# A change to a kernel

A Trainium2 kernel in raw Bass. Each change is traced through the code before it is run; then its result is given, and at the end why.

## The inputs

From the reference program:

~~~python
kernel_name = 'mk_adj_ffn_d1_adj_r2_8df035'
_drawn_inputs = setup_inputs
def setup_inputs(seed: int=0):
    np.random.seed(seed)
    _w = jnp.asarray
    def _rec_inputs():
        import jax
        import jax.numpy as jnp
        _gk = jax.random.key(seed)
        x = 4.136e-05 + 0.9999 * jax.random.normal(jax.random.fold_in(_gk, 1), (4096, 256), jnp.float32)
        _a = jax.random.bernoulli(jax.random.fold_in(_gk, 2), 0.000488281, (4096, 4096))
        _a = jnp.logical_or(_a, jnp.swapaxes(_a, -1, -2))
        _a = jnp.logical_or(_a, jnp.eye(4096, dtype=bool))
        _af = _a.astype(jnp.float32)
        adj = _af
        return (x, adj)
    x, adj = _rec_inputs()
    def _L0_gnn_setup():
        import jax, jax.numpy as jnp
        import numpy as np
        N = 8192
        D_IN = 256
        D_OUT = 256
        AVG_DEG = 32.0
        key = jax.random.key(seed)
        k1, k2, k3, k4 = jax.random.split(key, 4)
        p = AVG_DEG / N
        adjacency = (jax.random.uniform(k1, (N, N)) < p).astype(jnp.float32)
        adjacency = jnp.maximum(adjacency, adjacency.T)
        node_degree = jnp.sum(adjacency, axis=1, keepdims=True) + 1.0
        x = jax.random.normal(k2, (N, D_IN), dtype=jnp.float32)
        W = jax.random.normal(k3, (D_IN, D_OUT), dtype=jnp.float32) * (1.0 / np.sqrt(D_IN))
        b = jax.random.normal(k4, (D_OUT,), dtype=jnp.float32) * 0.01
        return {'x': x, 'adjacency': adjacency, 'node_degree': node_degree, 'W': W, 'b': b}
    _L0_gnn_all = _L0_gnn_setup()
    _L0_gnn_in = {k: v for k, v in _L0_gnn_all.items() if k in ('W', 'b')}
    del _L0_gnn_all
    def _L0_ffn_setup():
        import jax, jax.numpy as jnp
        import numpy as np
        IN_DIM = 256
        HID = 512
        E = 16
        TOPK = 2
        key = jax.random.key(seed)
        ks = jax.random.split(key, 8)
        s = 0.02
        x = jax.random.normal(ks[0], (4, 1024, IN_DIM), dtype=jnp.float32)
        Wr = jax.random.normal(ks[1], (IN_DIM, E), dtype=jnp.float32) * s
        br = jnp.zeros((E,), dtype=jnp.float32)
        W1 = jax.random.normal(ks[2], (E, IN_DIM, HID), dtype=jnp.float32) * s
        b1 = jnp.zeros((E, HID), dtype=jnp.float32)
        W2 = jax.random.normal(ks[3], (E, HID, IN_DIM), dtype=jnp.float32) * s
        b2 = jnp.zeros((E, IN_DIM), dtype=jnp.float32)
        return {'x': x, 'Wr': Wr, 'br': br, 'W1': W1, 'b1': b1, 'W2': W2, 'b2': b2}
    _L0_ffn_all = _L0_ffn_setup()
    _L0_ffn_in = {k: v for k, v in _L0_ffn_all.items() if k in ('Wr', 'br', 'W1', 'b1', 'W2', 'b2')}
    del _L0_ffn_all
    return {'x': x, 'adj': adj, 'L0_gnn_W': _L0_gnn_in['W'], 'L0_gnn_b': _L0_gnn_in['b'], 'L0_ffn_Wr': _L0_ffn_in['Wr'], 'L0_ffn_br': _L0_ffn_in['br'], 'L0_ffn_W1': _L0_ffn_in['W1'], 'L0_ffn_b1': _L0_ffn_in['b1'], 'L0_ffn_W2': _L0_ffn_in['W2'], 'L0_ffn_b2': _L0_ffn_in['b2']}
def setup_inputs(seed=0):
    import zlib
    import numpy as np
    out = dict(_drawn_inputs(seed))
    spreads = {'L0_ffn_br': (0.0, 0.287), 'L0_ffn_b1': (0.0, 0.8), 'L0_ffn_b2': (0.0, 0.272)}
    factors = {'L0_gnn_b': 8.0}
    for name, (base, spread) in spreads.items():
        noise = np.random.default_rng([zlib.crc32(name.encode()), seed]).standard_normal(out[name].shape)
        drawn = base * np.exp(spread * noise) if base else spread * noise
        out[name] = jnp.asarray(drawn.astype(out[name].dtype))
    for name, factor in factors.items():
        out[name] = (out[name] * factor).astype(out[name].dtype)
    return out
~~~

## The kernel

This version passes the check below. Parts that the changes do not touch are left out, as marked.

~~~python
from contextlib import ExitStack
import numpy as np
import concourse.bass as bass
from concourse import mybir
ALU = mybir.AluOpType
ACT = mybir.ActivationFunctionType
AX_X = mybir.AxisListType.X
F32 = mybir.dt.float32
F16 = mybir.dt.float16
I32 = mybir.dt.int32
U32 = mybir.dt.uint32
P = 128
N = 4096
D = 256
E = 16
H = 512
TOPK = 2
T = N // P
DC = D // P
HC = H // P
CH = 4
CW = N // CH
JC = CW // P
CAST = 3
DEPTH = 3
SG = 2.0 ** 8
QUEUE = ((0, 1), (2, 3))
FIRST = 2
TURN = 2
Q = 4
PQ = P // Q
RUN = 4
WE = 2 * (DC * H + HC * D)
EARLY = E // 2
G = 2 * CH
GRAPH = 4
XC = CH
XT = T // XC
XS = (3, 3, 3, 6)
HW = D + 2
EPS = 1e-5
CAP = N
BLOCKS = N * TOPK // P + E - 1
U = 8
ROUNDS = (BLOCKS + U - 1) // U
LATE = 4
PLACES = E * CAP + P
RW = 272
SX = 2.0 ** 11
SW = 2.0 ** 8
SH = 2.0 ** 6
def build(nc, x, adj, gnn_W, gnn_b, Wr, br, W1, b1, W2, b2, out):
    ctx = ExitStack()
    def sb(name, shape, dt):
        return ctx.enter_context(nc.sbuf_tensor(name, shape, dt))
    def sem(name):
        return ctx.enter_context(nc.semaphore(name))
    rows = nc.dram_tensor("rows", (PLACES, RW), F32, kind="Internal").ap()
    wall = sb("wall", [P, EARLY * WE + 2 * T * D + T * (HW + D)], F16)
    xin = wall[:, EARLY * WE:EARLY * WE + 2 * T * D].bitcast(F32).rearrange("p (n d) -> p n d", d=D)
    xscaled = wall[:, 0:2 * T * D].bitcast(F32).rearrange("p (n d) -> p n d", d=D)
    xparts = wall[:, EARLY * WE + 2 * T * D:].rearrange("p (n w) -> p n w", w=HW + D)
    xh, xl = xparts[:, :, 0:HW], xparts[:, :, HW:HW + D]
    def w_at(e, which, part):
        return e * WE + (2 * which + part) * DC * H
    abuf = sb("abuf", [P, 2 * Q * CW], F32)
    arrived = abuf[:, :].rearrange("p (k a w) -> p k a w", k=2, a=Q)
    b1all = abuf[:, :]
    a16 = sb("a16", [P, 2, CW], F16)
    at_xg = sb("at_xg", [P, 2 * U * RW], F16)
    at = at_xg[:, 0:CH * CW].rearrange("p (c w) -> p c w", c=CH)
    wst = sb("wst", [P, 2, DC * H], F32)
    hg = [a16[:, k, :].bitcast(F32) for k in range(2)]
    feat = sb("feat", [P, 2, TOPK, RW], F32)
    xgT = feat[:, :, 0, 0:D].bitcast(F16)
    xseT = sb("xseT", [P, 2, D], F32)
    xs, eT = xseT[:, 0, :], xseT[:, 1, :]
    hh = xseT[:, :, :].bitcast(F16)
    wg = sb("wg", [P, 2, DC, D], F16)
# ... lines 80 to 98 left out
    before = sb("before", [P, P], F16)
# ... lines 100 to 105 left out
    xf = sb("xf", [P, D], F32)
# ... lines 107 to 116 left out
    x1 = orows[:, 0, :]
# ... lines 118 to 121 left out
    padi = sb("padi", [P, E], I32)
    base = [orows[:, 7 - k, :] for k in range(2)]
    deg = sb("deg", [P, 2], F32)
    bst = sb("bst", [P, 6], F32)
    mv = sb("mv", [P, 2], F32)
    vr = sb("vr", [P, 2], F32)
    lg = sb("lg", [P, E], F32)
    ex2 = sb("ex2", [P, 1], F32)
    p8 = sb("p8", [P, 8], F32)
    i8 = sb("i8", [P, 8], U32)
    sc = sb("sc", [P, 8], F32)
    i2 = sb("i2", [P, 2], F32)
    oh = sb("oh", [P, 2, 2, E], F32)
# ... lines 135 to 151 left out
    banks = [ctx.enter_context(nc.psum_tensor(f"bank{i}", [P, 512], F32)) for i in range(8)]
# ... lines 153 to 160 left out
    S = {}
    def ev(name):
        if name not in S:
            S[name] = sem(name)
        return S[name]
    def after(eng, name, t):
        eng.wait_ge(ev(name), t + 1)
    def passed(eng):
        eng.sem_inc(ev("passed"), 1)
    CONSTANTS = 13
    base_out = [sem(f"base_out{k}") for k in range(2)]
    x_in = [sem(f"x_in{c}") for c in range(XC)]
    a_in = [sem(f"a_in{k}") for k in range(2)]
    w_in = [sem(f"w_in{k}") for k in range(2)]
    w_late = [sem(f"w_late{k}") for k in range(2)]
    listed = [sem(f"listed{c}") for c in range(2)]
    xg_in = [sem(f"xg_in{c}") for c in range(U)]
    added = [sem(f"added{k}") for k in range(2)]
    def after_added(eng, q, r):
        n = q * (U // 2) + r // 2
        eng.wait_ge(added[r % 2], (n + 1) * 16)
    def landed(eng, sems, q, r):
        eng.wait_ge(sems[r], (q + 1) * 16)
    x_v = x.rearrange("(b n q h) d -> b q n (h d)", b=Q, q=PQ, h=2)
    adj_v = adj.rearrange("(a n i h) (b c) -> n h b i a c", a=Q, i=PQ, h=2, b=Q)
    out_v = out.rearrange("(a n i h) d -> n h a i d", a=Q, i=PQ, h=2)
    def load_adj(eng, i, k, b):
        eng.dma_start(arrived[b * PQ:(b + 1) * PQ, k % 2, :, :],
                      adj_v[bass.ds(pair(i, k), 1), k % 2, b, :, :, :].rearrange("n i a c -> i (n a) c"))\
           .then_inc(a_in[k % 2], 16)
    def load_x(eng, c, b):
        eng.dma_start(xin[b * PQ:(b + 1) * PQ, c * XT:(c + 1) * XT, :].rearrange("p (n h) d -> p n (h d)", h=2),
                      x_v[b][:, c * XT // 2:(c + 1) * XT // 2, :]).then_inc(x_in[c], 16)
    consts = [(wg_arrival, gnn_W.rearrange("(c p) n -> p c n", p=P)),
              (wr[:, :, :], Wr.rearrange("(c p) n -> p c n", p=P)),
              (b2s, b2),
              (gb, gnn_b.rearrange("(a d) -> a d", a=1).broadcast_to([P, D])),
              (brb[:, :], br.rearrange("(a d) -> a d", a=1).broadcast_to([P, E]))]
    def tile(i, k):
        return i * RUN + k
    def pair(i, k):
        return i * (RUN // 2) + k // 2
    def chunk(k, c, ahead):
        return k + (c + ahead) // CH, (c + ahead) % CH
    def over_tiles(eng, step):
        for k in range(RUN):
            step(0, k)
        with eng.Fori(1, T // RUN - 1) as i:
            for k in range(RUN):
                step(i, k)
        for k in range(RUN + DEPTH):
            step(T // RUN - 1, k)
    def is_(t, cond):
        return cond(t) if isinstance(t, int) else True
    def over_blocks(eng, step):
        for q in range(LATE):
            for r in range(U):
                step(q, r)
        with eng.Fori(LATE, ROUNDS - 1) as q:
            for r in range(U):
                step(q, r)
        for r in range(BLOCKS + 2 - U * (ROUNDS - 1)):
            step(ROUNDS - 1, r)
    def late(q, r):
        return (U * q + r) // 2 if isinstance(q, int) and r % 2 and U * q + r < 4 * (E - EARLY) else None
    def w_dram(e, which):
        return (W1, W2)[which][bass.ds(e, 1), :, :].rearrange("a (c p) n -> p (a c) n", p=P)
    def staged(slot, which):
        return wst[:, slot, :].rearrange("p (c n) -> p c n", c=(DC, HC)[which])
    def shift(q, r, k):
        return q + (r + k) // U, (r + k) % U
    def exists(q, r):
        return not isinstance(q, int) or 0 <= U * q + r < BLOCKS
    def blk(q, r):
        return q * U + r
    block = ctx.enter_context(nc.Block())
    @block.sync
    def _(sp):
        for c in range(XC):
            for b in QUEUE[0]:
                load_x(sp, c, b)
            if c in (0, 2):
                for b in QUEUE[0]:
                    load_adj(sp, 0, c // 2, b)
        for dst, src in consts[0:2]:
            sp.dma_start(dst, src).then_inc(ev("consts_in"), 16)
        for dst, src in consts[2:]:
            sp.dma_start(dst, src).then_inc(ev("consts_in"), 16)
        def store_base(i, k):
            after(sp, "base_made", tile(i, k))
            sp.dma_start(out_v[bass.ds(pair(i, k), 1), k % 2, :, :, :].rearrange("n a i d -> (n a) i d"), base[k % 2])\
              .then_inc(base_out[k % 2], 16)
        def load_b1():
            sp.wait_ge(ev("cast"), T * CH)
            b1_v = b1.rearrange("(c e) h -> c (e h)", c=CH).unsqueeze(1)
            n = E * H // CH
            for c in range(CH):
                sp.dma_start(b1all[:, c * n:(c + 1) * n], b1_v[c].broadcast_to([P, n])).then_inc(ev("b1_in"), 16)
        def step(i, k):
            t = tile(i, k)
            if is_(t, lambda t: 3 <= t < T + 3):
                store_base(i, k - 3)
            if is_(t, lambda t: t + 2 < T):
                sp.wait_ge(ev("cast"), t * CH + CH)
                for b in QUEUE[0]:
                    load_adj(sp, i, k + 2, b)
            if isinstance(t, int) and t == T:
                load_b1()
            if isinstance(t, int) and t == 0:
                sp.wait_ge(ev("b2_cut"), 1)
                after(sp, "b2_zeros", 0)
                sp.dma_start(b2hl[E:2 * E, :], b2l).then_inc(ev("b2_in"), 16)
            if k % 2 == 0 and is_(t, lambda t: t < T):
                which = k // 2
                if is_(i, lambda i: i >= 1):
                    sp.wait_ge(ev("w_cut"), i * 2 + which - 1)
                sp.dma_start(staged(which, which), w_dram(i, which)).then_inc(w_in[which], 16)
# ... lines 278 to 280 left out
        for odd in (0, 1):
            sp.wait_ge(listed[odd], 16 * TOPK * T // 2)
        sp.wait_ge(ev("multiplied"), T * CH)
        sp.wait_ge(ev("padded_first"), 16 * FIRST)
        def load_block(q, r):
            if not isinstance(q, int) or q > 0:
                after_added(sp, q - 1, r)
                passed(sp)
            row = sp.value_load(tab[0:1, bass.ds(blk(q, r), 1)], min_val=0, max_val=PLACES - P)
            pads = sp.value_load(pads_before[0:1, bass.ds(blk(q, r), 1)], min_val=16, max_val=16 * (E + 1 - FIRST))
            sp.wait_ge(ev("padded"), pads)
            passed(sp)
            sp.dma_start(xg[r], rows[bass.ds(row, P), :]).then_inc(xg_in[r], 16)
        def load_late(j):
            sp.wait_ge(ev("w_cut"), 2 * EARLY + (j - 1 if j >= 2 else 0))
            sp.dma_start(staged(j % 2, j % 2), w_dram(EARLY + j // 2, j % 2)).then_inc(w_late[j % 2], 16)
        AHEAD = 4
        def bstep(q, r):
            if late(q, r) is not None and late(q, r) + 2 < 2 * (E - EARLY):
                load_late(late(q, r) + 2)
            nxt = shift(q, r, AHEAD)
            if exists(*nxt):
                load_block(*nxt)
# ... lines 304 to 312 left out
        def pooled_T(s):
            after(pe, "pooled", s)
            for c in range(DC):
                mm = pe.transpose(ps_T[:, c * P:(c + 1) * P], pooled[:, c * P:(c + 1) * P], id32[:, :])
            mm.then_inc(ev("pooled_T"), 1)
# ... lines 318 to 329 left out
        def xf_T(r):
            after(pe, "xf_made", r)
            for c in range(DC):
                mm = pe.transpose(ps_X[:, c * P:(c + 1) * P], xf[:, c * P:(c + 1) * P], id32[:, :])
            mm.then_inc(ev("xf_T"), 1)
        def logits(r):
            after(pe, "xf_T_copied", r)
            if is_(r, lambda r: r >= 1):
                after(pe, "lg_made", r - 1)
            for c in range(DC):
                mm = pe.matmul(ps_S[:, 0:E], xfT[:, c * P:(c + 1) * P], wr[:, c, :], start=c == 0, stop=c == DC - 1)
            mm.then_inc(ev("logits"), 1)
        def rank(v, odd):
            after(pe, "mask_made", v)
            pe.matmul(ps_P[:, 0:E], before[:, :], msk[:, odd, :], start=False, stop=True, skip_group_check=True)\
              .then_inc(ev("ranked"), 1)
        def count(v, odd):
            after(pe, "place_read", v)
            pe.matmul(ps_P[:, 0:E], rest[:, :], msk[:, odd, :], start=False, stop=True, skip_group_check=True)\
              .then_inc(ev("counted"), 1)
        def own_rows(t, odd):
            for part in (xh[:, bass.ds(t, 1), 0:D], xl[:, bass.ds(t, 1), :]):
                pe.matmul(ps_acc[odd][:, 0:D], id16[:, :], part.rearrange("p n d -> p (n d)"), start=False, stop=False)
        def step(i, k):
            t, odd = tile(i, k), k % 2
            s, r, v = t - 1, t - 2, t - 3
            has_t = is_(t, lambda t: t < T)
            has_s = is_(s, lambda s: 0 <= s < T)
            has_r = is_(r, lambda r: 0 <= r < T)
            has_v = is_(v, lambda v: 0 <= v < T)
            for g in range(G):
                c, half = divmod(g, 2)
                if has_t and not half:
                    pe.wait_ge(ev("at_made"), t * CH + c + 1)
                    if c == 0 and is_(t, lambda t: t >= 2):
                        after(pe, "pooled", t - 2)
                    if isinstance(t, int) and t == 0:
                        after(pe, f"x_cut{c}", 0)
                if has_t:
                    for j in range(g * JC // 2, (g + 1) * JC // 2):
                        w = at[:, c, :].rearrange("p (n i h) -> p n h i", n=JC // 2, h=2)[:, j % JC // 2, j % 2, :]
                        both = [lambda: pe.matmul(ps_acc[odd][:, 0:D + 1], w, xh[:, j, 0:D + 1],
                                                  start=j == 0, stop=j == T - 1),
                                lambda: pe.matmul(ps_acc[odd][:, 0:D], w, xl[:, j, :], start=False, stop=False)]
                        if j == T - 1:
                            both.reverse()
                        for product in both:
                            mm = product()
                    if half:
                        mm.then_inc(ev("multiplied"), 1)
                if g == 0 and has_t:
                    own_rows(t, odd)
                if g == 1 and has_v:
                    rank(v, 1 - odd)
                if g == 2 and has_s:
                    pooled_T(s)
                if g == 3 and has_r:
                    xf_T(r)
                if g == 5 and has_s:
                    graph_out(s)
                if g == 5 and has_v:
                    count(v, 1 - odd)
                if g == 6 and has_r:
                    logits(r)
# ... lines 394 to 400 left out
        def tokens_T(q, r):
            landed(pe, xg_in, q, r)
            for c in range(2 * DC):
                mm = pe.transpose(q_x[r % 2][:, c * P:(c + 1) * P], xg16[r][:, c * P:(c + 1) * P], id16[:, :])
            mm.then_inc(ev("tokens_T"), 1)
        expert = {}
        def expert_of(q, r):
            return pe.value_load(tab[0:1, bass.ds(blk(q, r) + P, 1)], min_val=0, max_val=E - 1)
# ... lines 409 to 422 left out
        def hidden_T(q, r):
            after(pe, "gelued", blk(q, r))
            for c in range(HC):
                mm = pe.transpose(q_g[r % 2][:, c * P:(c + 1) * P], hg[r % 2][:, c * P:(c + 1) * P], id32[:, :])
            mm.then_inc(ev("hidden_T"), 1)
# ... lines 428 to 453 left out
        def bstep(q, r):
            prev, prev2, nxt = shift(q, r, -1), shift(q, r, -2), shift(q, r, 1)
            if exists(q, r):
                hidden(q, r)
            if exists(*nxt):
                tokens_T(*nxt)
            if exists(*prev):
                hidden_T(*prev)
            if exists(*prev2):
                expert_out(*prev2)
        over_blocks(pe, bstep)
    @block.scalar
    def _(act):
        def cast(i, k, c):
            n = tile(i, k) * CH + c
            act.wait_ge(a_in[k % 2], pair(i, k) * 16 * Q + 16 * Q)
            if is_(n, lambda n: n >= 2):
                act.wait_ge(ev("at_made"), n - 1)
            w = CW // CH
            act.activation(a16[:, c % 2, :].rearrange("p (a w) -> p a w", a=Q),
                           arrived[:, k % 2, :, c * w:(c + 1) * w], ACT.Copy).then_inc(ev("cast"), 1)
        def cut_high_weights(i, which):
            act.wait_ge(w_in[which], i * 16 + 16)
            n = DC * H
            act.activation(wall[:, bass.ds(w_at(i, which, 0), n)], wst[:, which, :], ACT.Copy, scale=SW)\
               .then_inc(ev("w_high"), 1)
        def high_pooled_T(s):
            after(act, "pooled_T", s)
            if is_(s, lambda s: s >= 1):
                after(act, "graph_out", s - 1)
            act.activation(eTh, ps_T[:, 0:D], ACT.Copy, scale=0.5).then_inc(ev("pooled_T_high"), 1)
        def copy_xf_T(r):
            after(act, "xf_T", r)
            if is_(r, lambda r: r >= 1):
                after(act, "logits", r - 1)
            act.activation(xfT, ps_X[:, 0:D], ACT.Copy).then_inc(ev("xf_T_copied"), 1)
        def relu(s):
            after(act, "graph_out", s)
            if is_(s, lambda s: s >= 1):
                after(act, "xf_made", s - 1)
                after(act, "base_made", s - 1)
            act.activation(x1, ps_Z[:, 0:D], ACT.Relu, scale=2.0 / (SX * SW)).then_inc(ev("relued"), 1)
        def high_part(i, k):
            s = tile(i, k)
            after(act, "xf_made", s)
            if is_(s, lambda s: s >= 2):
                act.wait_ge(listed[k % 2], pair(i, k) * 16 * TOPK)
            act.activation(parts[k % 2][:, 0, :, :], xf_twice, ACT.Copy)\
               .then_inc(ev("high_made"), 1)
        def scale_base(i, k):
            r = tile(i, k)
            if is_(r, lambda r: r >= 2):
                act.wait_ge(base_out[k % 2], pair(i, k) * 16)
            if isinstance(r, int) and r < 2:
                act.wait_ge(ev("b2_in"), 16)
            act.activation(base[k % 2], xf[:, :], ACT.Copy, scale=1.0 / SX).then_inc(ev("base_scaled"), 1)
        def exps(v):
            after(act, "top_l", v)
            if is_(v, lambda v: v >= 1):
                after(act, "weight_put", v - 1)
            act.activation(ex2[:, :], p8[:, 0:1], ACT.Exp, scale=-1.0, bias=p8[:, 1:2]).then_inc(ev("exps_made"), 1)
        def normalize_x(s):
            if is_(s, lambda s: s >= 1):
                after(act, "pooled", s - 1)
            act.activation(xs, xin[:, bass.ds(s, 1), :].rearrange("p n d -> p (n d)"), ACT.Identity,
                           scale=rstd[:, bass.ds(s, 1)], bias=shift0[:, bass.ds(s, 1)]).then_inc(ev("xs_made"), 1)
        def scale_x(c):
            after(act, "x_shift", c)
            for k in range(XS[c], XT):
                n = c * XT + k
                last = act.activation(xscaled[:, n, :], xin[:, n, :], ACT.Identity, scale=rstd[:, n:n + 1],
                                      bias=shift0[:, n:n + 1])
            last.then_inc(ev("x_scaled"), 1)
            after(act, "x_scaled", c)
            after(act, "x_scaled_v", c)
            act.activation(xh[:, c * XT:(c + 1) * XT, 0:D], xscaled[:, c * XT:(c + 1) * XT, :], ACT.Copy)\
               .then_inc(ev("xh_made"), 1)
        for c in range(XC):
            for b in QUEUE[1]:
                load_x(act, c, b)
            if c in (0, 2):
                for b in QUEUE[1]:
                    load_adj(act, 0, c // 2, b)
        def more_adj(i, k):
            act.wait_ge(ev("cast"), tile(i, k) * CH - CH)
            for b in QUEUE[1]:
                load_adj(act, i, k, b)
        cast(0, 0, 0)
        scale_x(0)
        cast(0, 0, 1)
        scale_x(1)
        cast(0, 0, 2)
        scale_x(2)
        cast(0, 0, 3)
        more_adj(0, 2)
        scale_x(3)
        act.wait_ge(ev("consts_in"), 16 * len(consts))
        act.activation(gbm[:, :], gb, ACT.Copy, scale=SG).then_inc(ev("gb_high"), 1)
        act.activation(wg[:, 0, :, :], wg_arrival, ACT.Copy, scale=SW).then_inc(ev("wg_high"), 1)
        after(act, "b2_zeros", 0)
        act.activation(b2hl[0:E, :], b2s, ACT.Copy, scale=SW).then_inc(ev("b2_high"), 1)
        def step(i, k):
            t = tile(i, k)
            s, r, v = t - 1, t - 2, t - 3
            has_s = is_(s, lambda s: 0 <= s < T)
            has_r = is_(r, lambda r: 0 <= r < T)
            has_v = is_(v, lambda v: 0 <= v < T)
            for g in range(G):
                if g % 2 == 0:
                    k2, c2 = chunk(k, g // 2, CAST)
                    if is_(tile(i, k2), lambda t2: t2 < T and (t2, c2) != (0, 3)):
                        cast(i, k2, c2)
                if g == 1 and has_v:
                    exps(v)
                if g == 1 and is_(t, lambda t: 1 <= t < T - 2):
                    more_adj(i, k + 2)
                if g == 3 and has_s:
                    high_pooled_T(s)
                if g == 2 and has_r:
                    high_part(i, k - 2)
                    scale_base(i, k - 2)
                if g == 4 and has_r:
                    copy_xf_T(r)
                if g == 5 and k % 2 == 1 and is_(t, lambda t: t < T):
                    if isinstance(t, int) and t == 1:
                        for c in range(XC):
                            after(act, f"x_cut{c}", 0)
                    cut_high_weights(i, k // 2)
                if g == 6 and has_s:
                    relu(s)
                if g == 7 and is_(t, lambda t: t < T):
                    normalize_x(t)
        over_tiles(act, step)
        after(act, "x1_made", T - 1)
        act.wait_ge(ev("multiplied"), T * CH)
        def cut_high_late(j):
            act.wait_ge(w_late[j % 2], j // 2 * 16 + 16)
            n = DC * H
            a = w_at(EARLY + j // 2, j % 2, 0)
            act.activation(wall[:, a:a + n], wst[:, j % 2, :], ACT.Copy, scale=SW).then_inc(ev("w_high"), 1)
        def gelu(q, r):
            after(act, "biased", blk(q, r))
            act.activation(hg[r % 2], hg[r % 2], ACT.Gelu).then_inc(ev("gelued"), 1)
        def cut_high(q, r):
            after(act, "hidden_T", blk(q, r))
            if not isinstance(q, int) or blk(q, r) >= 2:
                after(act, "expert_out", blk(q, r) - 2)
            act.activation(hh[:, r % 2, :], q_g[r % 2][:, :], ACT.Copy, scale=SH).then_inc(ev("high_cut"), 1)
        def bstep(q, r):
            prev = shift(q, r, -1)
            if exists(q, r):
                gelu(q, r)
            if exists(*prev):
                cut_high(*prev)
            if late(q, r) is not None:
                cut_high_late(late(q, r))
        over_blocks(act, bstep)
    @block.vector
    def _(dve):
        V = dve
        def stats(c):
# ... lines 615 to 622 left out
            V.tensor_tensor(dif8[:, :], m_e, m_o, ALU.subtract).then_inc(ev("dif"), 1)
            V.tensor_tensor(var8[:, c, :], v_e, v_o, ALU.add).then_inc(ev("var_sum"), 1)
            after(V, "mean_sum", c)
            V.tensor_scalar(minus[:, c * XT:(c + 1) * XT], mean[:, c * XT:(c + 1) * XT], -0.5, None, ALU.mult)\
# ... lines 627 to 634 left out
            V.scalar_tensor_tensor(out=var8[:, c, :], in0=dif8[:, :], scalar=D / 4.0, in1=var8[:, c, :],
                                   op0=ALU.mult, op1=ALU.add).then_inc(ev("var_made"), 1)
            after(V, "var_made", c)
            V.tensor_scalar(var8[:, c, :], var8[:, c, :], 1.0 / D, EPS, ALU.mult, ALU.add)\
             .then_inc(ev("var_eps"), 1)
            after(V, "var_eps", c)
            V.tensor_scalar(var8[:, c, :], var8[:, c, :], SX ** -2, None, ALU.mult).then_inc(ev("var_ready"), 1)
        def low_x(eng, c):
            after(eng, "xh_made", c)
            eng.tensor_tensor(xl[:, c * XT:(c + 1) * XT, :], xscaled[:, c * XT:(c + 1) * XT, :], xh[:, c * XT:(c + 1) * XT, 0:D], ALU.subtract)\
               .then_inc(ev(f"x_cut{c}"), 1)
        V.memset(b2hl[:, :], 0.0).then_inc(ev("b2_zeros"), 1)
        V.memset(gb_ones[:, :], SX * SW / 2.0 / SG / (P // 2)).then_inc(ev("gb_ones"), 1)
        V.memset(xh[:, :, D:D + 2], 1.0).then_inc(ev("ones_made"), 1)
        def transpose_chunk(i, k, c):
            n = tile(i, k) * CH + c
            after(V, "cast", n)
            if is_(n, lambda n: n >= CH):
                V.wait_ge(ev("multiplied"), n - CH + 1)
            V.transpose(at[:, c, :].bitcast(I32).rearrange("p (n a i) -> p a n i", a=Q, i=PQ),
                        a16[:, c % 2, :].bitcast(I32).rearrange("p (a n q) -> p a n q", a=Q, q=PQ))\
             .then_inc(ev("at_made"), 1)
        def scale_some(c):
            after(V, "rstd_made", c)
            after(V, "mean_made", c)
            for k in range(XS[c]):
                n = c * XT + k
                last = V.tensor_scalar(xscaled[:, n, :], xin[:, n, :], mean[:, n:n + 1], rstd[:, n:n + 1],
                                       ALU.subtract, ALU.mult)
            last.then_inc(ev("x_scaled_v"), 1)
# ... lines 665 to 676 left out
        V.scalar_tensor_tensor(out=wg[:, 1, :, :], in0=wg_arrival, scalar=SW, in1=wg[:, 0, :, :],
                               op0=ALU.mult, op1=ALU.subtract).then_inc(ev("wg_cut"), 1)
        after(V, "gb_high", 0)
        V.scalar_tensor_tensor(out=gbm[P // 2:P, :], in0=gb[P // 2:P, :], scalar=SG, in1=gbm[P // 2:P, :],
                               op0=ALU.mult, op1=ALU.subtract).then_inc(ev("gb_cut"), 1)
        after(V, "b2_high", 0)
        V.scalar_tensor_tensor(out=b2l, in0=b2s, scalar=SW, in1=b2hl[0:E, :],
                               op0=ALU.mult, op1=ALU.subtract).then_inc(ev("b2_cut"), 1)
        def pool_x(s, odd):
            V.wait_ge(ev("multiplied"), s * CH + CH)
            V.tensor_scalar(deg[:, 0:1], ps_acc[odd][:, D:D + 1], 1.0, None, ALU.max).then_inc(ev("degree"), 1)
            after(V, "degree", s)
            V.reciprocal(deg[:, 1:2], deg[:, 0:1]).then_inc(ev("dinv"), 1)
            after(V, "xs_made", s)
            if is_(s, lambda s: s >= 1):
                after(V, "pooled_T", s - 1)
            after(V, "dinv", s)
            V.scalar_tensor_tensor(out=pooled[:, :], in0=ps_acc[odd][:, 0:D], scalar=deg[:, 1:2], in1=xs,
                                   op0=ALU.mult, op1=ALU.add).then_inc(ev("pooled"), 1)
        def low_pooled_T(s):
            after(V, "pooled_T_high", s)
            V.scalar_tensor_tensor(out=eTl, in0=ps_T[:, 0:D], scalar=0.5, in1=eTh,
                                   op0=ALU.mult, op1=ALU.subtract).then_inc(ev("pooled_T_low"), 1)
        def cut_low_weights(i, which):
            after(V, "w_high", i * 2 + which)
            n = DC * H
            V.scalar_tensor_tensor(out=wall[:, bass.ds(w_at(i, which, 1), n)], in0=wst[:, which, :], scalar=SW,
                                   in1=wall[:, bass.ds(w_at(i, which, 0), n)],
                                   op0=ALU.mult, op1=ALU.subtract).then_inc(ev("w_cut"), 1)
        def graph_add(s):
            after(V, "relued", s)
            V.tensor_tensor(x1, x1, xin[:, bass.ds(s, 1), :].rearrange("p n d -> p (n d)"), ALU.add)\
             .then_inc(ev("x1_made"), 1)
            after(V, "x1_made", s)
            V.bn_stats(bst[:, :], x1).then_inc(ev("x1_stats"), 1)
            after(V, "x1_stats", s)
            passed(V)
            V.bn_aggr(mv[:, :], bst[:, :]).then_inc(ev("x1_aggr"), 1)
            after(V, "x1_aggr", s)
            V.tensor_scalar(vr[:, 0:1], mv[:, 1:2], EPS, SX ** -2, ALU.add, ALU.mult).then_inc(ev("x1_var"), 1)
        def norm_x1(s):
            after(V, "x1_rstd", s)
            if is_(s, lambda s: s >= 1):
                after(V, "xf_T", s - 1)
                after(V, "low_made", s - 1)
                after(V, "base_scaled", s - 1)
            V.tensor_scalar(xf[:, :], x1, mv[:, 0:1], vr[:, 1:2], ALU.subtract, ALU.mult)\
             .then_inc(ev("xf_made"), 1)
        def top2(i, k):
            r, odd = tile(i, k), k % 2
            after(V, "logits", r)
            V.scalar_tensor_tensor(out=lg[:, :], in0=ps_S[:, 0:E], scalar=1.0 / SX, in1=brb[:, :],
                                   op0=ALU.mult, op1=ALU.add).then_inc(ev("lg_made"), 1)
            after(V, "lg_made", r)
            if is_(r, lambda r: r >= 1):
                after(V, "exps_made", r - 1)
            passed(V)
            V.max(p8[:, :], lg[:, :]).then_inc(ev("top_l"), 1)
            after(V, "top_l", r)
            passed(V)
            V.max_index(i8[:, :], p8[:, :], lg[:, :]).then_inc(ev("top_i"), 1)
            after(V, "top_i", r)
            V.tensor_copy(i2[:, :], i8[:, 0:2]).then_inc(ev("top_if"), 1)
            after(V, "top_if", r)
            V.tensor_tensor(oh[:, odd, :, :], iota_e[:, :].unsqueeze(1).broadcast_to([P, 2, E]),
                            i2[:, :].unsqueeze(2).broadcast_to([P, 2, E]), ALU.is_equal).then_inc(ev("hot"), 1)
            after(V, "hot", r)
            if is_(r, lambda r: r >= 2):
                after(V, "counted", r - 2)
            V.tensor_tensor(msk[:, odd, :], oh[:, odd, 0, :], oh[:, odd, 1, :], ALU.add).then_inc(ev("mask_made"), 1)
        def put_places(i, j):
            v, odd = tile(i, j), j % 2
# ... lines 749 to 777 left out
        def step(i, k):
            t, odd = tile(i, k), k % 2
            s, r, v = t - 1, t - 2, t - 3
            has_s = is_(s, lambda s: 0 <= s < T)
            has_r = is_(r, lambda r: 0 <= r < T)
            has_v = is_(v, lambda v: 0 <= v < T)
            for g in range(G):
                if g % 2 == 0:
                    k2, c2 = chunk(k, g // 2, TURN)
                    if is_(tile(i, k2), lambda t2: 1 <= t2 < T):
                        transpose_chunk(i, k2, c2)
                if g == 0 and has_s:
                    pool_x(s, 1 - odd)
                if g == 1 and has_r:
                    norm_x1(r)
                if g == 3 and has_v:
                    put_places(i, k - 3)
                if g == 4 and has_s:
                    low_pooled_T(s)
                if g == 6 and k % 2 == 1 and is_(t, lambda t: t < T):
                    cut_low_weights(i, k // 2)
                if g == 7 and has_s:
                    graph_add(s)
                if g == 7 and has_r:
                    top2(i, k - 2)
# ... lines 803 to 815 left out
        V.scalar_tensor_tensor(out=padi[:, :], in0=padf[:, 0, :], scalar=float(PLACES), in1=padf[:, 1, :],
                               op0=ALU.mult, op1=ALU.add).then_inc(ev("pads_placed"), 1)
        V.scalar_tensor_tensor(out=nblk[:, :], in0=cnt[:, :], scalar=2.0 ** 23, in1=first_block[:, :],
                               op0=ALU.subtract, op1=ALU.subtract).then_inc(ev("table_step"), 1)
# ... lines 820 to 825 left out
        V.wait_ge(ev("table_step"), 4)
        V.tensor_reduce(cum[:, :], tmp3, AX_X, ALU.add).then_inc(ev("table_step"), 1)
        V.wait_ge(ev("table_step"), 5)
        V.tensor_scalar(cum[:, :], cum[:, :], iota_p[:, 0:1], None, ALU.is_le).then_inc(ev("table_step"), 1)
        V.wait_ge(ev("table_step"), 6)
        V.tensor_reduce(tbl[:, 0:1], cum[:, :], AX_X, ALU.add).then_inc(ev("table_step"), 1)
        V.tensor_tensor_reduce(out=junk[:, 0, :], in0=cum[:, :], in1=nblk[:, :], scale=1.0, scalar=0.0,
                               op0=ALU.mult, op1=ALU.add, accum_out=tbl[:, 1:2]).then_inc(ev("table_step"), 1)
        V.wait_ge(ev("table_step"), 8)
        V.tensor_scalar(tbl[:, 4:5], tbl[:, 0:1], float(E - 1), None, ALU.min).then_inc(ev("table_step"), 1)
# ... lines 836 to 839 left out
        V.wait_ge(ev("table_step"), 10)
        V.scalar_tensor_tensor(out=tbl[:, 3:4], in0=tbl[:, 0:1], scalar=float(CAP), in1=tbl[:, 2:3],
                               op0=ALU.mult, op1=ALU.add).then_inc(ev("table_step"), 1)
        V.wait_ge(ev("table_step"), 11)
        V.tensor_scalar(tbl[:, 3:4], tbl[:, 3:4], float(E * CAP), None, ALU.min).then_inc(ev("table_step"), 1)
        after(V, "table_T", 0)
        V.tensor_scalar(pads_before, ps_R[0:1, 2 * P:3 * P], 16.0, None, ALU.max).then_inc(ev("pads_table"), 1)
        V.tensor_copy(tab[:, :], ps_R[0:1, 0:2 * P]).then_inc(ev("table_made"), 1)
        V.tensor_scalar(tbl[:, 5:6], tbl[:, 1:2], odd_p[:, 0:1], 0.5, ALU.add, ALU.mult)\
         .then_inc(ev("earlier_step"), 1)
        after(V, "earlier_step", 0)
        V.tensor_scalar(tbl[:, 5:6], tbl[:, 5:6], -0.25, 2.0 ** 23, ALU.add, ALU.add).then_inc(ev("earlier_step"), 1)
        after(V, "earlier_step", 1)
        V.tensor_scalar(tbl[:, 5:6], tbl[:, 5:6], 2.0 ** 23, 16.0, ALU.subtract, ALU.mult)\
# ... lines 854 to 861 left out
        after(V, "table_made", 0)
        V.wait_ge(ev("b1_in"), 16 * CH)
        for k in range(2):
            V.wait_ge(base_out[k], 16 * T // 2)
        def copy_tokens_T(q, r):
            after(V, "tokens_T", blk(q, r))
            if not isinstance(q, int) or blk(q, r) >= 2:
                after(V, "hidden", blk(q, r) - 2)
            V.tensor_copy(xgT[:, r % 2, :], q_x[r % 2][:, 0:2 * D]).then_inc(ev("tokens_T_copied"), 1)
        def expert_of(q, r):
            return V.value_load(tab[0:1, bass.ds(blk(q, r) + P, 1)], min_val=0, max_val=E - 1)
        def bias1(q, r, e):
            after(V, "hidden", blk(q, r))
            if not isinstance(q, int) or blk(q, r) >= 2:
                after(V, "hidden_T", blk(q, r) - 2)
            V.scalar_tensor_tensor(out=hg[r % 2], in0=q_h[r % 2][:, :], scalar=1.0 / (SX * SW),
                                   in1=b1all[:, bass.ds(e * H, H)],
                                   op0=ALU.mult, op1=ALU.add).then_inc(ev("biased"), 1)
        def cut_low(q, r):
            after(V, "high_cut", blk(q, r))
            V.scalar_tensor_tensor(out=hl[:, r % 2, :], in0=q_g[r % 2][:, :], scalar=SH, in1=hh[:, r % 2, :],
                                   op0=ALU.mult, op1=ALU.subtract).then_inc(ev("low_cut"), 1)
        def weigh(q, r):
            after(V, "expert_out", blk(q, r))
            if not isinstance(q, int) or q > 0:
                after_added(V, q - 1, r)
            V.tensor_scalar(orow[r], q_o[r % 2][:, 0:D], info[r][:, 1:2].bitcast(F32), None, ALU.mult)\
             .then_inc(ev("weighted"), 1)
        def cut_low_late(j):
            after(V, "w_high", 2 * EARLY + j)
            n = DC * H
            a, b = w_at(EARLY + j // 2, j % 2, 0), w_at(EARLY + j // 2, j % 2, 1)
            V.scalar_tensor_tensor(out=wall[:, b:b + n], in0=wst[:, j % 2, :], scalar=SW, in1=wall[:, a:a + n],
                                   op0=ALU.mult, op1=ALU.subtract).then_inc(ev("w_cut"), 1)
# ... lines 896 to 912 left out
    def _(pool):
        L = pool
# ... lines 915 to 917 left out
        L.affine_select(out=id32[:, :], in_=id32[:, :], compare_op=ALU.not_equal, fill=1.0, base=0,
                        pattern=[[-1, P]], channel_multiplier=1).then_inc(ev("p_id32"), 1)
# ... lines 920 to 922 left out
        L.affine_select(out=before[:, :], in_=ones16[:, :], compare_op=ALU.is_gt, fill=0.0, base=0,
                        pattern=[[1, P]], channel_multiplier=-1).then_inc(ev("constants"), 1)
# ... lines 925 to 933 left out
        L.affine_select(out=rest[:, :], in_=ones16[:, :], compare_op=ALU.is_ge, fill=0.0, base=0,
                        pattern=[[-1, P]], channel_multiplier=1).then_inc(ev("constants"), 1)
# ... lines 936 to 938 left out
        L.affine_select(out=run[:, :], in_=run[:, :], compare_op=ALU.is_ge, fill=0.0, base=0,
                        pattern=[[0, E]], channel_multiplier=-1).then_inc(ev("p_run"), 1)
# ... lines 941 to 947 left out
        after(L, "pad_zero", 0)
        L.iota(pad[:, D:D + 1].bitcast(I32), [[0, 1]], base=N, channel_multiplier=1).then_inc(ev("pad_made"), 1)
        L.memset(sel[:, :], 0.0).then_inc(ev("sel_made"), 1)
        for k in range(2):
# ... lines 952 to 954 left out
        def rstd0(c):
            after(L, "var_ready", c)
            cols = slice(c * XT, (c + 1) * XT)
            L.tensor_tensor(rstd[:, cols], var8[:, c, :], mhalf[:, :], ALU.pow).then_inc(ev("rstd_made"), 1)
            after(L, "rstd_made", c)
            after(L, "minus_made", c)
            L.tensor_tensor(shift0[:, cols], minus[:, cols], rstd[:, cols], ALU.mult).then_inc(ev("x_shift"), 1)
        def low0(c):
            after(L, "xh_made", c)
            L.tensor_tensor(xl[:, c * XT:(c + 1) * XT, :], xscaled[:, c * XT:(c + 1) * XT, :], xh[:, c * XT:(c + 1) * XT, 0:D], ALU.subtract)\
             .then_inc(ev(f"x_cut{c}"), 1)
        rstd0(0)
        rstd0(1)
        low0(0)
        rstd0(2)
        rstd0(3)
        after(L, "pad_made", 0)
        L.dma_start(rows[E * CAP:PLACES, :], pad[:, :]).then_inc(ev("padded"), 16)
        low0(2)
        L.wait_ge(ev("constants"), CONSTANTS)
        L.wait_ge(ev("ones_made"), 1)
        L.memset(tri, 1.0).then_inc(ev("tri_ones"), 1)
        after(L, "tri_ones", 0)
        L.affine_select(out=tri, in_=tri, compare_op=ALU.is_ge, fill=0.0, base=0,
                        pattern=[[1, E], [-1, E]], channel_multiplier=0).then_inc(ev("tri_made"), 1)
        for c in range(XC):
            after(L, f"x_cut{c}", 0)
        def rstd1(s):
            after(L, "x1_var", s)
            L.tensor_tensor(vr[:, 1:2], vr[:, 0:1], mhalf[:, 0:1], ALU.pow).then_inc(ev("x1_rstd"), 1)
        def make_base(i, k):
            after(L, "base_scaled", tile(i, k))
            L.tensor_tensor(base[k % 2], base[k % 2], x1, ALU.add).then_inc(ev("base_made"), 1)
        def low_part(s, odd):
            after(L, "high_made", s)
            L.tensor_tensor(parts[odd][:, 1, :, :], xf_twice, parts[odd][:, 0, :, :], ALU.subtract)\
             .then_inc(ev("low_made"), 1)
        def list_tokens(s, odd):
            after(L, "placed", s)
            after(L, "rows_put", s)
            after(L, "weight0_put", s)
            after(L, "weight_put", s)
            after(L, "high_made", s)
            after(L, "low_made", s)
            passed(L)
            for k in range(TOPK):
                at_place = bass.IndirectOffsetOnAxis(ap=posi[:, odd, k:k + 1].bitcast(U32), axis=0)
                L.indirect_dma_start(rows, at_place, feat[:, odd, k, :], None).then_inc(listed[odd], 16)
        def step(i, k):
            t, odd = tile(i, k), k % 2
            r, v = t - 2, t - 3
            if is_(r, lambda r: 0 <= r < T):
                rstd1(r)
                low_part(r, odd)
                make_base(i, k - 2)
            if is_(v, lambda v: 0 <= v < T):
                list_tokens(v, 1 - odd)
        over_tiles(L, step)
        after(L, "pads_placed", 0)
        L.wait_ge(ev("padded"), 16)
        passed(L)
# ... lines 1016 to 1032 left out
        def bstep(q, r):
            prev2 = shift(q, r, -2)
            if exists(*prev2):
                add_results(*prev2)
        over_blocks(L, bstep)
    ctx.close()
_INS = ['x', 'adj', 'L0_gnn_W', 'L0_gnn_b', 'L0_ffn_Wr', 'L0_ffn_br', 'L0_ffn_W1', 'L0_ffn_b1', 'L0_ffn_W2', 'L0_ffn_b2']
_OUTS = [((N, D), 'float32')]
def kernel(**inputs):
# ... lines 1042 to 1047 left out
    for name in _INS:
        a = _np.ascontiguousarray(inputs[name])
        arrays[f"in_{name}_dram"] = a
        args.append(nc.dram_tensor(f"in_{name}_dram", a.shape, _mybir.dt.from_np(a.dtype), kind="ExternalInput").ap())
    for i, (shape, dtype) in enumerate(_OUTS):
        dt = _mybir.dt.from_np(_np.dtype(dtype))
        args.append(nc.dram_tensor(f"out_{i}_dram", shape, dt, kind="ExternalOutput").ap())
# ... lines 1055 to 1059 left out
~~~

## The check

Each version is built for the chip and then run in the instruction-level simulator with its race detector on. The run must end, and the outputs must be finite and agree with the reference within bounds. A version can fail by a data race, a semaphore race, a deadlock, NaN or inf, wrong values, a read of memory that it has not written, or a refusal by the build. The simulator fills memory that was never written with NaN and refuses most reads of bytes that still belong to an earlier tile.

## Change 1, to the kernel above

~~~diff
--- before.py
+++ after.py
@@ -21,7 +21,7 @@
 CH = 4
 CW = N // CH
 JC = CW // P
-CAST = 3
+AB = 4
 DEPTH = 3
 SG = 2.0 ** 8
 QUEUE = ((0, 1), (2, 3))
@@ -63,14 +63,14 @@
     xh, xl = xparts[:, :, 0:HW], xparts[:, :, HW:HW + D]
     def w_at(e, which, part):
         return e * WE + (2 * which + part) * DC * H
-    abuf = sb("abuf", [P, 2 * Q * CW], F32)
-    arrived = abuf[:, :].rearrange("p (k a w) -> p k a w", k=2, a=Q)
-    b1all = abuf[:, :]
-    a16 = sb("a16", [P, 2, CW], F16)
+    abuf = sb("abuf", [P, AB * Q * CW], F16)
+    arrived = abuf[:, :].rearrange("p (k a w) -> p k a w", k=AB, a=Q)
+    b1all = abuf[:, :].bitcast(F32)
+    hgs = sb("hgs", [P, 2, H], F32)
     at_xg = sb("at_xg", [P, 2 * U * RW], F16)
     at = at_xg[:, 0:CH * CW].rearrange("p (c w) -> p c w", c=CH)
     wst = sb("wst", [P, 2, DC * H], F32)
-    hg = [a16[:, k, :].bitcast(F32) for k in range(2)]
+    hg = [hgs[:, k, :] for k in range(2)]
     feat = sb("feat", [P, 2, TOPK, RW], F32)
     xgT = feat[:, :, 0, 0:D].bitcast(F16)
     xseT = sb("xseT", [P, 2, D], F32)
@@ -125,6 +125,7 @@
     bst = sb("bst", [P, 6], F32)
     mv = sb("mv", [P, 2], F32)
     vr = sb("vr", [P, 2], F32)
+    bs = sb("bs", [P, 2], F32)
     lg = sb("lg", [P, E], F32)
     ex2 = sb("ex2", [P, 1], F32)
     p8 = sb("p8", [P, 8], F32)
@@ -170,7 +171,7 @@
     CONSTANTS = 13
     base_out = [sem(f"base_out{k}") for k in range(2)]
     x_in = [sem(f"x_in{c}") for c in range(XC)]
-    a_in = [sem(f"a_in{k}") for k in range(2)]
+    a_in = [sem(f"a_in{k}") for k in range(AB)]
     w_in = [sem(f"w_in{k}") for k in range(2)]
     w_late = [sem(f"w_late{k}") for k in range(2)]
     listed = [sem(f"listed{c}") for c in range(2)]
@@ -185,9 +186,9 @@
     adj_v = adj.rearrange("(a n i h) (b c) -> n h b i a c", a=Q, i=PQ, h=2, b=Q)
     out_v = out.rearrange("(a n i h) d -> n h a i d", a=Q, i=PQ, h=2)
     def load_adj(eng, i, k, b):
-        eng.dma_start(arrived[b * PQ:(b + 1) * PQ, k % 2, :, :],
+        eng.dma_start(arrived[b * PQ:(b + 1) * PQ, k % AB, :, :],
                       adj_v[bass.ds(pair(i, k), 1), k % 2, b, :, :, :].rearrange("n i a c -> i (n a) c"))\
-           .then_inc(a_in[k % 2], 16)
+           .then_inc(a_in[k % AB], 16)
     def load_x(eng, c, b):
         eng.dma_start(xin[b * PQ:(b + 1) * PQ, c * XT:(c + 1) * XT, :].rearrange("p (n h) d -> p n (h d)", h=2),
                       x_v[b][:, c * XT // 2:(c + 1) * XT // 2, :]).then_inc(x_in[c], 16)
@@ -239,9 +240,6 @@
         for c in range(XC):
             for b in QUEUE[0]:
                 load_x(sp, c, b)
-            if c in (0, 2):
-                for b in QUEUE[0]:
-                    load_adj(sp, 0, c // 2, b)
         for dst, src in consts[0:2]:
             sp.dma_start(dst, src).then_inc(ev("consts_in"), 16)
         for dst, src in consts[2:]:
@@ -251,7 +249,7 @@
             sp.dma_start(out_v[bass.ds(pair(i, k), 1), k % 2, :, :, :].rearrange("n a i d -> (n a) i d"), base[k % 2])\
               .then_inc(base_out[k % 2], 16)
         def load_b1():
-            sp.wait_ge(ev("cast"), T * CH)
+            sp.wait_ge(ev("at_made"), T * CH)
             b1_v = b1.rearrange("(c e) h -> c (e h)", c=CH).unsqueeze(1)
             n = E * H // CH
             for c in range(CH):
@@ -260,10 +258,6 @@
             t = tile(i, k)
             if is_(t, lambda t: 3 <= t < T + 3):
                 store_base(i, k - 3)
-            if is_(t, lambda t: t + 2 < T):
-                sp.wait_ge(ev("cast"), t * CH + CH)
-                for b in QUEUE[0]:
-                    load_adj(sp, i, k + 2, b)
             if isinstance(t, int) and t == T:
                 load_b1()
             if isinstance(t, int) and t == 0:
@@ -464,14 +458,6 @@
         over_blocks(pe, bstep)
     @block.scalar
     def _(act):
-        def cast(i, k, c):
-            n = tile(i, k) * CH + c
-            act.wait_ge(a_in[k % 2], pair(i, k) * 16 * Q + 16 * Q)
-            if is_(n, lambda n: n >= 2):
-                act.wait_ge(ev("at_made"), n - 1)
-            w = CW // CH
-            act.activation(a16[:, c % 2, :].rearrange("p (a w) -> p a w", a=Q),
-                           arrived[:, k % 2, :, c * w:(c + 1) * w], ACT.Copy).then_inc(ev("cast"), 1)
         def cut_high_weights(i, which):
             act.wait_ge(w_in[which], i * 16 + 16)
             n = DC * H
@@ -506,7 +492,9 @@
                 act.wait_ge(base_out[k % 2], pair(i, k) * 16)
             if isinstance(r, int) and r < 2:
                 act.wait_ge(ev("b2_in"), 16)
-            act.activation(base[k % 2], xf[:, :], ACT.Copy, scale=1.0 / SX).then_inc(ev("base_scaled"), 1)
+            after(act, "base_scale", r)
+            after(act, "base_shift", r)
+            act.activation(base[k % 2], x1, ACT.Identity, scale=bs[:, 0:1], bias=bs[:, 1:2]).then_inc(ev("base_made"), 1)
         def exps(v):
             after(act, "top_l", v)
             if is_(v, lambda v: v >= 1):
@@ -531,22 +519,8 @@
         for c in range(XC):
             for b in QUEUE[1]:
                 load_x(act, c, b)
-            if c in (0, 2):
-                for b in QUEUE[1]:
-                    load_adj(act, 0, c // 2, b)
-        def more_adj(i, k):
-            act.wait_ge(ev("cast"), tile(i, k) * CH - CH)
-            for b in QUEUE[1]:
-                load_adj(act, i, k, b)
-        cast(0, 0, 0)
-        scale_x(0)
-        cast(0, 0, 1)
-        scale_x(1)
-        cast(0, 0, 2)
-        scale_x(2)
-        cast(0, 0, 3)
-        more_adj(0, 2)
-        scale_x(3)
+        for c in range(XC):
+            scale_x(c)
         act.wait_ge(ev("consts_in"), 16 * len(consts))
         act.activation(gbm[:, :], gb, ACT.Copy, scale=SG).then_inc(ev("gb_high"), 1)
         act.activation(wg[:, 0, :, :], wg_arrival, ACT.Copy, scale=SW).then_inc(ev("wg_high"), 1)
@@ -559,14 +533,8 @@
             has_r = is_(r, lambda r: 0 <= r < T)
             has_v = is_(v, lambda v: 0 <= v < T)
             for g in range(G):
-                if g % 2 == 0:
-                    k2, c2 = chunk(k, g // 2, CAST)
-                    if is_(tile(i, k2), lambda t2: t2 < T and (t2, c2) != (0, 3)):
-                        cast(i, k2, c2)
                 if g == 1 and has_v:
                     exps(v)
-                if g == 1 and is_(t, lambda t: 1 <= t < T - 2):
-                    more_adj(i, k + 2)
                 if g == 3 and has_s:
                     high_pooled_T(s)
                 if g == 2 and has_r:
@@ -648,11 +616,12 @@
         V.memset(xh[:, :, D:D + 2], 1.0).then_inc(ev("ones_made"), 1)
         def transpose_chunk(i, k, c):
             n = tile(i, k) * CH + c
-            after(V, "cast", n)
+            V.wait_ge(a_in[k % AB], (tile(i, k) - k % AB) * (16 * Q // AB) + 16 * Q)
             if is_(n, lambda n: n >= CH):
                 V.wait_ge(ev("multiplied"), n - CH + 1)
             V.transpose(at[:, c, :].bitcast(I32).rearrange("p (n a i) -> p a n i", a=Q, i=PQ),
-                        a16[:, c % 2, :].bitcast(I32).rearrange("p (a n q) -> p a n q", a=Q, q=PQ))\
+                        arrived[:, k % AB, :, c * CW // CH:(c + 1) * CW // CH].bitcast(I32)
+                        .rearrange("p a (n q) -> p a n q", q=PQ))\
              .then_inc(ev("at_made"), 1)
         def scale_some(c):
             after(V, "rstd_made", c)
@@ -719,7 +688,9 @@
             if is_(s, lambda s: s >= 1):
                 after(V, "xf_T", s - 1)
                 after(V, "low_made", s - 1)
-                after(V, "base_scaled", s - 1)
+                after(V, "base_made", s - 1)
+            V.tensor_scalar(bs[:, 0:1], vr[:, 1:2], 1.0 / SX, 1.0, ALU.mult, ALU.add).then_inc(ev("base_scale"), 1)
+            V.tensor_scalar(bs[:, 1:2], mv[:, 0:1], vr[:, 1:2], -1.0 / SX, ALU.mult, ALU.mult).then_inc(ev("base_shift"), 1)
             V.tensor_scalar(xf[:, :], x1, mv[:, 0:1], vr[:, 1:2], ALU.subtract, ALU.mult)\
              .then_inc(ev("xf_made"), 1)
         def top2(i, k):
@@ -843,6 +814,7 @@
         V.wait_ge(ev("table_step"), 11)
         V.tensor_scalar(tbl[:, 3:4], tbl[:, 3:4], float(E * CAP), None, ALU.min).then_inc(ev("table_step"), 1)
         after(V, "table_T", 0)
+        after(V, "low_made", T - 1)
         V.tensor_scalar(pads_before, ps_R[0:1, 2 * P:3 * P], 16.0, None, ALU.max).then_inc(ev("pads_table"), 1)
         V.tensor_copy(tab[:, :], ps_R[0:1, 0:2 * P]).then_inc(ev("table_made"), 1)
         V.tensor_scalar(tbl[:, 5:6], tbl[:, 1:2], odd_p[:, 0:1], 0.5, ALU.add, ALU.mult)\
@@ -963,13 +935,19 @@
             after(L, "xh_made", c)
             L.tensor_tensor(xl[:, c * XT:(c + 1) * XT, :], xscaled[:, c * XT:(c + 1) * XT, :], xh[:, c * XT:(c + 1) * XT, 0:D], ALU.subtract)\
              .then_inc(ev(f"x_cut{c}"), 1)
+        for b in range(Q):
+            load_adj(L, 0, 0, b)
         rstd0(0)
         rstd0(1)
+        for b in range(Q):
+            load_adj(L, 0, 1, b)
         low0(0)
         rstd0(2)
         rstd0(3)
         after(L, "pad_made", 0)
         L.dma_start(rows[E * CAP:PLACES, :], pad[:, :]).then_inc(ev("padded"), 16)
+        for b in range(Q):
+            load_adj(L, 0, 2, b)
         low0(2)
         L.wait_ge(ev("constants"), CONSTANTS)
         L.wait_ge(ev("ones_made"), 1)
@@ -979,12 +957,15 @@
                         pattern=[[1, E], [-1, E]], channel_multiplier=0).then_inc(ev("tri_made"), 1)
         for c in range(XC):
             after(L, f"x_cut{c}", 0)
+        def more_adj(i, k):
+            t = tile(i, k)
+            if is_(t, lambda t: t >= AB):
+                L.wait_ge(ev("at_made"), t * CH - (AB - 1) * CH)
+            for b in range(Q):
+                load_adj(L, i, k, b)
         def rstd1(s):
             after(L, "x1_var", s)
             L.tensor_tensor(vr[:, 1:2], vr[:, 0:1], mhalf[:, 0:1], ALU.pow).then_inc(ev("x1_rstd"), 1)
-        def make_base(i, k):
-            after(L, "base_scaled", tile(i, k))
-            L.tensor_tensor(base[k % 2], base[k % 2], x1, ALU.add).then_inc(ev("base_made"), 1)
         def low_part(s, odd):
             after(L, "high_made", s)
             L.tensor_tensor(parts[odd][:, 1, :, :], xf_twice, parts[odd][:, 0, :, :], ALU.subtract)\
@@ -1003,10 +984,11 @@
         def step(i, k):
             t, odd = tile(i, k), k % 2
             r, v = t - 2, t - 3
+            if is_(t, lambda t: t + AB - 1 < T):
+                more_adj(i, k + AB - 1)
             if is_(r, lambda r: 0 <= r < T):
                 rstd1(r)
                 low_part(r, odd)
-                make_base(i, k - 2)
             if is_(v, lambda v: 0 <= v < T):
                 list_tokens(v, 1 - odd)
         over_tiles(L, step)
~~~

### Trace

1. Hunks in order.
- `CAST = 3` goes, `AB = 4` comes.
- `abuf` becomes F16 `[P, AB*Q*CW]`, `arrived` gets four slots, `b1all` is a bitcast, `a16` goes, and `hgs` holds `hg`.
- `bs` `[P, 2]` F32 is new.
- `a_in` grows to four semaphores and `load_adj` uses slot `k % AB`.
- Sync loses its adjacency loads, and `load_b1` waits on `at_made`.
- Scalar loses `cast`, `more_adj` and its adjacency loads. `scale_base` now reads `x1` and `bs` and increments `base_made`.
- Vector: `transpose_chunk` reads `arrived`. `norm_x1` writes `bs` and waits `base_made`. A `low_made` wait precedes `pads_before`.
- Pool issues all adjacency loads and loses `make_base`.

2. Sizes. The old `abuf` was 2*4*1024*4 = 32768 bytes per partition; the new one is 4*4*1024*2 = 32768. `b1all` is 8192 floats = E*H = 16*512. `a16` was 4096 bytes and `hgs` is 2*512*4 = 4096. Only the 8 bytes of `bs`, plus any padding, are added.

3. Is the load legal? `adj` is float32 in DRAM and `arrived` is F16, so the DMA casts. The Trainium skill's DMA page ties a cast to the software descriptor path on GpSimd, and every `load_adj` call now passes `L`. Both sides are [32, 4, 1024]. Values 0 and 1 are exact in F16.

4. Is the transpose operand the same data? The old copy put `arrived[:, k%2, a, c*256+w]` at `a16[a*256+w]`, then viewed it as I32 (a=4, n=4, q=32). The new operand slices columns c*256 to c*256+256 of each `a`. Bitcast gives 128 words, rearranged to n=4, q=32. The shape is [P,4,4,32], matching the output. The `a` step is 512 words and every start is even in F16, so words are aligned. The values agree with the old path.

5. Does each transpose wait for the right arrival? The wait is `(tile(i, k) - k % AB) * 16 + 64`. Tile 0 waits 64 on slot 0. Tile 4, reached as k2=4 with i=0, waits 4*16+64 = 128 on slot 0. Tile 18 (i=4, k=2) waits 16*16+64 = 320 on slot 2; it is that slot's fifth load, 5*64 = 320. Tile 31 waits 28*16+64 = 512 on slot 3, the eighth load. Could a later load's early increments fill the count? `more_adj` for t waits `at_made` at least (t-3)*4, meaning tile t-4 is wholly transposed, and those transposes already required the full older count. All four DMAs of one tile are needed to reach each threshold.

6. Is a slot overwritten while read? Tile 4 waits `at_made` >= 4, tile 18 waits 60 (tiles 0 to 14), tile 31 waits 112 (tiles 0 to 27). The increment sits on the transpose itself, so completion is what counts. Tiles 0, 1, 2 and 3 take empty slots. Coverage: three are preloaded, step t=0 loads 3, and t=28 loads 31 (28+3 < 32). In the loop i = 1..6 the largest is 27+3 = 30. The pair index for k=3..6 is `i*2 + k//2`, parity k%2, as needed.

7. Can Pool's new waits close a cycle? At step t Pool waits for tile t-1's last transpose, which Vector issues at its step t-1, g=2. Before it Vector needs `x1_rstd` of t-3 and `low_made` of t-4, both from Pool steps before t, and `base_made` of t-4 from Scalar. Vector's step t at g=4 reads tile t+1, loaded at Pool step t-2. For t=0 tile 1 is preloaded. `list_tokens(t-4)` at Pool step t-1 needs `put_places` at Vector step t-1, g=3, which needs no Pool work after step t-1's `rstd1`. No cycle.

8. Prologue. `load_adj(L, 0, 0, b)` is issued before any `rstd0`, so tile 0's transposes cannot close a cycle with the statistics. Tile 1's loads follow `rstd0(1)`, whereas its first transpose is in `step`. The lines that place tile 0's transposes are left out. `scale_x` now runs 0 to 3, and `low0(0)` needs only `scale_x(0)`.

9. Is the base formula equal? Old: `xf/SX + x1`, with xf = (x1-m)*v, v = rstd*SX. New: x1*(v/SX + 1) - m*v/SX. `bs[:, 0:1]` is v/SX + 1 and `bs[:, 1:2]` is m*v*(-1/SX). The same number up to rounding. An ACTIVATE computes func(scale*in+bias) with `[128,1]` operands, as the Trainium skill's ScalarE page says.

10. Are `bs`, `mv`, `vr`, `x1` ordered? `norm_x1(s)` waits `x1_rstd(s)`, which follows `x1_aggr` and `x1_var`. Scalar waits `base_scale` and `base_shift` before reading. The next write of `bs` waits `base_made(s-1)`. The next `bn_aggr` into `mv` follows `relued(s)`, and `relu` waits `base_made(s-1)`, which itself waited for the reads of `mv` and `vr`. `x1` is rewritten by `relu` only after `base_made` and `xf_made`. The two `bs` columns are disjoint.

11. Does Scalar wait on itself badly? At step t, `scale_base(t-2)` at g=2 increments `base_made`; `relu(t-1)` at g=6 waits for it, later in the same queue. Sync stores t-3 and `base_out` guards the slot as before.

12. Waits lost with removed blocks. `xf` is rewritten after `xf_T`, `low_made` and, through `high_made`, the Scalar read; the base no longer reads it. `base_made` used to imply that Pool had finished `low_part`, and the added `after(V, "low_made", T - 1)` restores this before `pads_before` and `tab` are written. `cast` also ordered Scalar's work ahead of Vector's: `ps_T`'s rewrite follows `pooled(s)`, after Vector's `low_pooled_T(s-1)`, which waited for `pooled_T_high`. `ps_X` is guarded by `logits(r-1)` waiting for `xf_T_copied`, on PE's in-order queue. `xs`, `p8` and `wall` keep `xs_made`, `exps_made` and `w_high`.

13. Late reuse. `load_b1` waits `at_made` >= 128, so every read of `abuf` has ended. `hg` no longer overlaps anything. `bias1` writes it before `gelu` reads it, and `hidden_T` guards reuse. Sync's weight loads still follow `b2_cut` at t=0.

14. Weighing. No printed line gives a fault. The riskiest new access is Pool's casting DMA into a slot Vector may still read, closed by `L.wait_ge(ev("at_made"), t * CH - (AB - 1) * CH)`; next is `bs`, closed by the `base_made` wait. What remains is hidden aliasing around the table phase and left-out users of the removed names. The forecast is that the version passes.

Verdict before the run: it passes the check (chance of passing: 80 in 100).

### Result

The version passed the check. It also gave the right result on a Trainium2 chip.

## Why change 1 passed

A near version failed with a data race:

~~~text
RaceCondition: Single-core race (core 0)
WRITE(xf) without proper synchronization with prior op READ(xf) which is Pool instruction #293, but this WRITE is only synchronized with Pool instructions through #292.
Prior Instruction I-12427 :  PL TensorTensor wait:S[high_made]>=32 out=[dt.float16@feat_set+1344:[[2176, 128], [544, 2], [1, 256]]] in=[dt.float32@xf_set:[[256, 128], [0, 2], [1, 256]], dt.float16@feat_set+1088:[[2176, 128], [544, 2], [1, 256]]] op=AluOpType.subtract  update:S[low_made]++1
[cut]
~~~

From that version to this one:

~~~diff
--- before.py
+++ after.py
@@ -815,4 +815,5 @@
         V.tensor_scalar(tbl[:, 3:4], tbl[:, 3:4], float(E * CAP), None, ALU.min).then_inc(ev("table_step"), 1)
         after(V, "table_T", 0)
+        after(V, "low_made", T - 1)
         V.tensor_scalar(pads_before, ps_R[0:1, 2 * P:3 * P], 16.0, None, ALU.max).then_inc(ev("pads_table"), 1)
         V.tensor_copy(tab[:, :], ps_R[0:1, 0:2 * P]).then_inc(ev("table_made"), 1)
~~~

The version could most easily have broken after the last tile. Pool's `low_part(31)` reads `xf` through `xf_twice`. Inside the loop the next `norm_x1` waits for `low_made` of the previous tile, but tile 31 has no successor.

In the near version a later WRITE(xf) met exactly that read: Pool #293 waits `high_made` >= 32, so it is tile 31's subtraction. The write was synchronized only through #292, likely tile 31's `rstd1`, whose `x1_rstd` Vector awaits in `norm_x1`. The message does not name the writer. The two versions differ only by `after(V, "low_made", T - 1)`, placed before the writes of `pads_before` and `tab`, so one of these, or a write ordered after them, likely lies in the bytes of `xf`; their declarations are left out.

The rule is a Trainium skill page's: engines run in parallel and only a semaphore orders them. The message applies it.

Before the change `base_made` came from Pool's `make_base`, issued after `low_part`, so a wait on tile 31's `base_made` would also have covered that read. The change moves the increment to Scalar. Which wait carried the order to the late write then is not shown by the printed lines; likely one on `base_made`.

The other risky reuse, the four slots of `arrived`, is held by `L.wait_ge(ev("at_made"), t * CH - (AB - 1) * CH)`: tile 31 waits 112, so tiles 0 to 27 are transposed.

The trace in hindsight. Step 12 decided it: it saw that `base_made` had implied the end of Pool's `low_part`, and that the new `low_made` wait restores the order before `pads_before` and `tab`. The near run bears that out. The recounts hold: 320 for tile 18, 512 for tile 31, and 60 and 112 on `at_made`. Step 12 named `xf` only for its rewrites and did not say that the late writes touch its bytes; the earlier wait on `base_made` that it presumes is unprinted. Step 7's claim about `put_places`, and step 8 on tile 0's transposes, rest on left-out lines. The result settles step 14's doubt about aliasing around the table phase for this run.

To carry over. When a semaphore's increment moves to another engine, list what the old engine had issued before it, and check that the last iteration's reads are still awaited before their buffer is reused after the loop.
